# A change to a kernel

A Trainium2 kernel in raw Bass. Each change is traced through the code before it is run; then its result is given, and at the end why.

## The inputs

From the reference program:

~~~python
kernel_name = 'mk_vit_tower_d1_tok_img768_r4_e442e7'
~~~

The reference program's inputs, by name, type and shape:

~~~text
x: float32 [64, 3, 224, 224]
L0_tok_W: float32 [192, 768]
L0_tok_b: float32 [192]
L0_attn_qkv_w: float32 [576, 192]
L0_attn_qkv_b: float32 [576]
L0_attn_ln_g: float32 [192]
L0_attn_ln_b: float32 [192]
L0_ffn_W1: float32 [8, 768, 192]
L0_ffn_b1: float32 [8, 768]
L0_ffn_W2: float32 [8, 192, 768]
L0_ffn_b2: float32 [8, 192]
L0_ffn_Wr1: float32 [192, 192]
L0_ffn_br1: float32 [192]
L0_ffn_Wr2: float32 [8, 192]
L0_ffn_br2: float32 [8]
~~~

## The kernel

This version passes the check below. Parts that the changes do not touch are left out, as marked.

~~~python
from contextlib import ExitStack
import concourse.bass as bass
from concourse import mybir
F32 = mybir.dt.float32
F16 = mybir.dt.float16
BF16 = mybir.dt.bfloat16
U32 = mybir.dt.uint32
I32 = mybir.dt.int32
U16 = mybir.dt.uint16
ALU = mybir.AluOpType
ACT = mybir.ActivationFunctionType
AX = mybir.AxisListType
P = 128
IMAGES = 64
TOKENS = 196
DIM = 192
HI = DIM - P
# ... lines 18 to 24 left out
HALF = TOKENS // 2
# ... lines 26 to 39 left out
BODY_PAIRS = 2
BODY_STEPS = BODY_PAIRS * STEPS
BODIES = PAIRS // BODY_PAIRS
DRAIN = 3
EXPERTS = 8
HIDDEN = 768
FCH = HIDDEN // P
GT = 256
GTILES = GT // P
ROWS_ALL = IMAGES * TOKENS
FGROUPS = ROWS_ALL // GT
T = 512
TJ = T // P
NT = (2 * ROWS_ALL + EXPERTS * (T - 1)) // T
CAP = ROWS_ALL
XROW = 2 * DIM
TAIL = 8
ROW = XROW + 16
# ... lines 58 to 63 stand in the diff
    if not isinstance(value, int) or value > 0:
        eng.wait_ge(sem, value)
class Step:
    def __init__(self, body, kk, ahead):
        k = kk + ahead
        self.s = body * BODY_STEPS + k
        self.pair = body * BODY_PAIRS + k // STEPS
        self.there = not isinstance(body, int) or 0 <= self.s < ALL_STEPS
        self.q = (k // STEPS) % 2
        self.odd = k % 2
        self.group = k % GROUPS
        self.image = (k // GROUPS) % PAIR
        self.first = k % STEPS == 0
        self.before = body + (k // STEPS) // 2
class Pair:
    def __init__(self, body, kk, ahead):
        k = kk // STEPS + ahead
        self.u = body * BODY_PAIRS + k
        self.there = not isinstance(body, int) or 0 <= self.u < PAIRS
        self.q = k % 2
        self.before = body + k // 2
# ... lines 85 to 93 left out
def attention_phase(nc, x_t, w_tok, w_qk_a, w_qk_b, w_v_a, w_v_b, b_tok, b_qk, b_v, ln_cols, row_consts, ident_in,
                    h_dram, att_dram):
    ctx = ExitStack()
    with ctx:
        def sb(name, shape, dt=F32):
            return ctx.enter_context(nc.sbuf_tensor(name, shape, dt))
        def ps(name, shape, dt=F32):
            return ctx.enter_context(nc.psum_tensor(name, shape, dt))
        def sem(name):
            return ctx.enter_context(nc.semaphore(name))
# ... lines 104 to 113 left out
        wqk_bl = sb("wqk_bl", [HI, 2 * GROUPS, P], BF16)
# ... lines 115 to 117 left out
        wv_bl = sb("wv_bl", [HI, DIM], BF16)
# ... lines 119 to 124 left out
        ident = sb("ident", [P, P])
# ... lines 126 to 169 left out
        consts_set = sem("consts_set")
# ... lines 171 to 209 left out
        LOADS = [(wqk_a, w_qk_a), (wqk_b, w_qk_b), (wv_a, w_v_a), (wv_b, w_v_b), (btok, b_tok),
                 (bqk, b_qk), (bv, b_v), (lnc, ln_cols), (rowc, row_consts), (ident, ident_in)]
# ... lines 212 to 217 left out
        CONSTS = 10 + 2 + 8
        block = ctx.enter_context(nc.Block())
        @block.sync
        def _(sp):
            def load_x(pr):
                if pr.there:
                    if not isinstance(pr.u, int) or pr.u >= 2:
                        sp.wait_ge(p_ready[1], patch_uses(pr.u - 2))
                    sp.dma_start(x_buf[pr.q][:], x_t[bass.ds(pr.u, 1)].rearrange("o p c n -> (o p) c n")
# ... lines 227 to 240 left out
            def rows(dram, pr):
                return dram[bass.ds(pr.u, 1)].rearrange("o c p e -> p (o c) e")
# ... lines 243 to 276 left out
        def _(pe):
# ... lines 278 to 301 left out
            def transpose_xn(pr, n):
                if pr.there:
                    if n == 0:
                        pe.wait_ge(xn_ready, pr.u + 1)
                    bank, ready = claim(pr, n)
                    for c in range(TILES):
                        last = nc.tensor.transpose(bank[:, c * HALF:(c + 1) * HALF], xn[:, c, n, :],
                                                   ident[0:HALF, 0:HALF])
                    last.then_inc(ready, 1)
            def project_qk(pr, i):
                if pr.there:
                    if i == 0:
                        pe.wait_ge(x_split, 4 * (pr.u + 1))
                    bank, ready = claim(pr, 2 + i)
                    out = bank[:, 0:COLS]
# ... lines 317 to 320 left out
                    nc.tensor.matmul(out, wqk_bl[:, i, :], x_b[0:HI, :], start=False, stop=True).then_inc(ready, 1)
            def project_v(pr, im, tiles):
# ... lines 323 to 327 left out
                if pr.there:
                    for c in tiles:
# ... lines 330 to 336 left out
                        last = nc.tensor.matmul(out, x_b[0:HI, tokens], wv_bl[:], start=False, stop=True)
                    if c == 1:
                        last.then_inc(p_ready[im], 1)
            def transpose_back(st):
                if st.there:
# ... lines 342 to 344 left out
                    for u in range(2):
                        last = nc.tensor.transpose(m_bank[0:HALF, u * P:(u + 1) * P],
                                                   mixed[st.odd][:, u * HALF:(u + 1) * HALF], ident[:])
                    last.then_inc(back_ready, 1)
# ... lines 349 to 351 left out
            def scores(st, heads):
                if st.there:
# ... lines 354 to 356 left out
                    for hh in heads:
                        head = HG * st.group + hh
                        wait(pe, max_ready, HG * st.s + hh - 1)
                        for u in range(2):
                            last = nc.tensor.matmul(s_bank[hh % 2][0:HALF, u, 0:TOKENS],
# ... lines 362 to 364 left out
                        last.then_inc(s_ready, 1)
            def scores_less_max(st, heads):
                if st.there:
                    if heads[0] == 0:
                        pe.wait_ge(max_rows_ready, st.s + 1)
                    for hh in heads:
                        head = HG * st.group + hh
                        wait(pe, probs_ready, HG * st.s + hh - 1)
                        for v in range(2):
                            out = t_bank[hh % 2][0:HALF, v, 0:TOKENS]
                            last = nc.tensor.matmul(out, k_stack[st.q][:, head, head_cols(st, v)],
                                                    q_stack[st.q][:, head, head_cols(st)], start=True, stop=True)
                        last.then_inc(t_ready, 1)
            def mix(st):
                if st.there:
# ... lines 380 to 383 left out
                    for v in range(2):
                        for hh in range(HG):
                            last = nc.tensor.matmul(o_bank[32 * hh:32 * hh + 32, 0:TOKENS],
                                                    v_buf[st.q][:, 2 * st.image + v, HG * st.group + hh, :],
                                                    probs[st.odd][:, hh, v, :], start=(v == 0), stop=(v == 1))
                    last.then_inc(o_ready, 1)
            def transpose_max(st):
                if st.there:
                    pe.wait_ge(max_parts_ready, st.s + 1)
                    wait(pe, att_ready, st.s - 2)
                    for u in range(2):
                        last = nc.tensor.transpose(max_tr[:, u, 0:HALF], max_parts[st.odd][:, u, :],
                                                   ident16[0:HALF, 0:HALF])
                    last.then_inc(max_tr_ready, 1)
# ... lines 398 to 424 left out
            def fill_pipeline():
                first, second = Pair(0, 0, 0), Pair(0, 0, 1)
                for pr in (first, second):
# ... lines 428 to 430 left out
                    if pr is first:
                        pe.wait_ge(weights_in, 16 * len(LOADS))
                        pe.wait_ge(consts_set, CONSTS)
# ... lines 434 to 457 left out
        def _(dve):
# ... lines 459 to 471 left out
            for i in range(2):
                nc.vector.memset(v_buf[i][:], 0.0).then_inc(consts_set, 1)
                nc.vector.memset(max_parts[i][:], 0.0).then_inc(consts_set, 1)
            nc.vector.memset(padded[:], 0.0).then_inc(consts_set, 1)
            nc.vector.memset(minus_half[:], -0.5).then_inc(consts_set, 1)
            nc.vector.memset(one_eps[:], 1.0 + EPS).then_inc(consts_set, 1)
            nc.vector.memset(eps_sq[:], EPS * EPS).then_inc(consts_set, 1)
            dve.wait_ge(consts_set, 8)
            for i in range(2):
                nc.vector.memset(v_buf[i][:, :, :, HEAD_DIM:HEAD_DIM + 1], 1.0).then_inc(consts_set, 1)
            dve.wait_ge(weights_in, 16 * len(LOADS))
            nc.vector.tensor_scalar(bq_scaled[:], bqk[:, 0:GROUPS], rowc[:, 0:1], None, ALU.mult
                                    ).then_inc(consts_set, 1)
            nc.vector.tensor_copy(ident16[:], ident[:]).then_inc(consts_set, 1)
            parts = ((wqk_a, wqk_ah, wqk_al, P), (wqk_b, wqk_bh, wqk_bl, HI), (wv_a, wv_ah, wv_al, P),
                     (wv_b, wv_bh, wv_bl, HI))
            for whole, high, low, n in parts:
                nc.vector.tensor_copy(high[:], whole[:]).then_inc(consts_set, 1)
            dve.wait_ge(consts_set, CONSTS - 4)
            for whole, high, low, n in parts:
                nc.vector.tensor_tensor(low[:], whole[0:n], high[0:n], ALU.subtract).then_inc(consts_set, 1)
# ... lines 493 to 550 left out
            def split_low(pr):
                if pr.there:
                    dve.wait_ge(x_high, 2 * (pr.u + 1))
                    nc.vector.tensor_tensor(x_al[:], xt_a[:], x_ah[:], ALU.subtract).then_inc(x_split, 2)
                    nc.vector.tensor_tensor(x_b[HI:P, :], xt_b[HI:P, :], x_b[HI:P, :], ALU.subtract
# ... lines 556 to 623 left out
        def _(act):
            def high_patches(pr, tile):
                if pr.there:
# ... lines 627 to 631 left out
                    nc.scalar.copy(x_hi[:, :, cols], x_buf[pr.q][:, :, cols]).then_inc(x_hi_ready, 1)
# ... lines 633 to 635 left out
            for i in range(2):
                for hh in range(HG):
                    nc.scalar.copy(k_stack[i][PARTS:STACK, hh::HG, :],
                                   rowc[PARTS:STACK, 2 + hh:3 + hh].unsqueeze(2).to_broadcast(
                                       [STACK - PARTS, GROUPS, COLS])).then_inc(max_weights_set, 1)
            act.wait_ge(consts_set, CONSTS)
# ... lines 642 to 649 left out
            def copy_mixed(st):
                if st.there:
                    act.wait_ge(o_ready, st.s + 1)
                    wait(act, back_ready, st.s - 1)
                    nc.scalar.copy(mixed[st.odd][:], o_bank[:, 0:TOKENS]).then_inc(mixed_ready, 1)
            def copy_max_rows(st):
                if st.there:
# ... lines 657 to 661 left out
                    nc.scalar.copy(out, max_tr[PARTS:STACK, :, 0:HALF].unsqueeze(1)
# ... lines 663 to 669 left out
            def split_high(pr):
                if pr.there:
                    act.wait_ge(xt_a_ready, pr.u + 1)
                    nc.scalar.copy(x_ah[:], xt_a[:]).then_inc(x_high, 1)
                    act.wait_ge(xt_b_ready, pr.u + 1)
                    nc.scalar.copy(x_b[:], xt_b[:]).then_inc(x_high, 1)
# ... lines 676 to 689 left out
            def take_high(pr, which):
                if pr.there:
# ... lines 692 to 695 left out
                    nc.scalar.copy(qk_hi[:, tiles, :], qk[:, tiles, :]).then_inc(hi_ready, 1)
# ... lines 697 to 741 left out
        def _(pool):
# ... lines 743 to 753 left out
            def layernorm(pr):
                if pr.there:
# ... lines 756 to 761 left out
                    for n, f0, c0, nf in ((0, 0, 0, P), (1, P, 0, HI), (1, P, HI, HI)):
# ... lines 763 to 787 left out
            def step(body, kk):
                k = kk % STEPS
                if kk == -1:
                    first = Pair(0, 0, 0)
                    split_patches(first)
                    pool.wait_ge(consts_set, CONSTS)
# ... lines 794 to 813 left out
def expert_phase(nc, h_dram, att_dram, w1_a, w1_b, w2, b1, wr1_a, wr1_b, br1, wr2_a, wr2_b, br2, b2, expert_ids,
                 ident_in, packed, slots, total_rows, out):
    ctx = ExitStack()
    with ctx:
        def sb(name, shape, dt=F32):
            return ctx.enter_context(nc.sbuf_tensor(name, shape, dt))
        def ps(name, shape, dt=F32):
            return ctx.enter_context(nc.psum_tensor(name, shape, dt))
        def sem(name):
            return ctx.enter_context(nc.semaphore(name))
        stage_a = [sb(f"stage_a{i}", [P, HIDDEN]) for i in range(2)]
        stage_m = [sb(f"stage_m{i}", [P, HIDDEN]) for i in range(2)]
        stage_n = [sb(f"stage_n{i}", [P, HIDDEN]) for i in range(2)]
        stage_2 = [sb(f"stage_2{i}", [P, FCH * DIM]) for i in range(2)]
        pack = [sb(f"pack{i}", [P, PACK], BF16) for i in range(2)]
        b1_rows = sb("b1_rows", [EXPERTS * FCH, P])
        b1_rest = [sb(f"b1_rest{i}", [EXPERTS * FCH, P]) for i in range(2)]
        b1_split = sb("b1_split", [EXPERTS * FCH, 3, P], BF16)
# ... lines 832 to 835 left out
        r1_b = sb("r1_b", [HI, DIM])
        r1_bias = sb("r1_bias", [P, 2])
        r2_a = sb("r2_a", [P, EXPERTS])
        r2_b = sb("r2_b", [HI, EXPERTS])
        r2_bias = sb("r2_bias", [P, GTILES, EXPERTS])
        ids = sb("ids", [P, EXPERTS])
        ident = sb("ident2", [P, P])
# ... lines 843 to 846 left out
        before = sb("before", [P, P], BF16)
# ... lines 848 to 856 left out
        row = [sb(f"row{i}", [P, GTILES, ROW], BF16) for i in range(RING)]
# ... lines 858 to 876 left out
        tiles_i = sb("tiles_i", [P, EXPERTS], I32)
        tiles_s = sb("tiles_s", [P, EXPERTS], I32)
        scan = [sb(f"scan{i}", [P, 4 + EXPERTS]) for i in range(4)]
        tile_no = sb("tile_no", [P, NT])
        row_no = sb("row_no", [P, TJ])
        dummy_no = sb("dummy_no", [P, TJ])
        past = sb("past", [P, NT, EXPERTS])
        past_tiles = sb("past_tiles", [P, NT, EXPERTS])
        expert_f = sb("expert_f", [P, NT])
        start_f = sb("start_f", [P, NT])
        local = sb("local", [P, NT])
        is_expert = sb("is_expert", [P, NT, EXPERTS])
        count_f = sb("count_f", [P, NT])
        wanted = sb("wanted", [P, NT])
        latest = sb("latest", [P, NT])
        offset = sb("offset", [P, NT])
        low_row = sb("low_row", [P, NT])
        high_row = sb("high_row", [P, NT])
        expert_c = sb("expert_c", [P, NT])
        above = sb("above", [P, NT, TJ])
        below = sb("below", [P, NT, TJ])
        blank = sb("blank", [P, TJ * ROW], U16)
        expert_i = sb("expert_i", [P, NT], I32)
        base_i = sb("base_i", [P, NT], I32)
        valid = sb("valid", [P, NT, TJ])
# ... lines 902 to 911 stand in the diff
        dest = [sb(f"dest{i}", [P, TJ], I32) for i in range(2)]
        mh = [sb(f"mh{i}", [P, T], BF16) for i in range(MID)]
        ml = [sb(f"ml{i}", [P, T], BF16) for i in range(MID)]
        y_out = [sb(f"y_out{i}", [P, TJ, DIM]) for i in range(2)]
        bank = [ps(f"bank{i}", [P, 512]) for i in range(8)]
        x_bank = [bank[i].rearrange("p (b n) -> p b n", b=2) for i in range(2)]
        r_bank = [bank[2 + i].rearrange("p (b n) -> p b n", b=2) for i in range(2)]
        score_bank = [bank[4 + i][:, 0:GTILES * EXPERTS].rearrange("p (j e) -> p j e", j=GTILES) for i in range(2)]
# ... lines 920 to 925 stand in the diff
        bias_split = sem("bias_split")
        bias_stored = sem("bias_stored")
        stage_in = [sem(f"stage_in{i}") for i in range(2)]
        w_hi_ready = sem("w_hi_ready")
        w1_lo_ready = sem("w1_lo_ready")
        w2_lo_ready = sem("w2_lo_ready")
        pack_stored = [sem(f"pack_stored{i}") for i in range(2)]
        consts_set = sem("consts_set2")
        masks_set = sem("masks_set")
        rows_in = [sem(f"rows_in{i}") for i in range(2)]
        y_ready = sem("y_ready")
        y_stored = [sem(f"y_stored{i}") for i in range(2)]
        stats_ready = sem("stats_ready2")
        meanvar_ready = sem("meanvar_ready2")
        var_ready = sem("var_ready2")
        rstd_ready = sem("rstd_ready2")
        xn_ready = sem("xn_ready2")
        hi_ready = sem("hi_ready2")
        lo_ready = sem("lo_ready2")
        token_ready = sem("token_ready")
        xt_ps_ready = sem("xt_ps_ready")
        xt_ready = sem("xt_ready")
        r1_ready = sem("r1_ready")
        rh_ready = sem("rh_ready")
        score_ps_ready = sem("score_ps_ready")
        routed = sem("routed")
        expd_ready = sem("expd_ready")
        gates_ready = sem("gates_ready")
        place_ps_ready = sem("place_ps_ready")
        placed = sem("placed")
        blank_set = sem("blank_set")
# ... lines 957 to 966 stand in the diff
        ml_ready = sem("ml_ready")
        used = sem("used")
        evicted = sem("evicted")
        added = sem("added")
# ... lines 971 to 977 stand in the diff
        PLAN = 29
        def groups(*stages):
            return [(g, stage) for g, stage in stages if 0 <= g < FGROUPS]
        def split_at(it):
            return it // 5 if it % 5 == 2 and it // 5 < EXPERTS else None
        block = ctx.enter_context(nc.Block())
        def by_tokens(dram):
            return dram[0:ROWS_ALL].rearrange("(g t) e -> g t e", t=GT)
        def rows(dram, g):
            return dram[g:g + 1].rearrange("o (p j) e -> p (o j) e", p=P)
        @block.sync
        def _(sp):
            def load_rows(g):
                if g < FGROUPS:
                    wait(sp, y_ready, g - 1)
                    sp.dma_start(h_in[g % 2][:], rows(h_dram, g)).then_inc(rows_in[g % 2], 16)
                    sp.dma_start(a_in[g % 2][:], rows(att_dram, g)).then_inc(rows_in[g % 2], 16)
            def store_rows(g):
                sp.wait_ge(y_ready, g + 1)
                sp.dma_start(rows(by_tokens(total_rows), g), y_buf[g % 2][:]).then_inc(y_stored[g % 2], 16)
            def load_expert(e):
# ... lines 999 to 1004 left out
                sp.dma_start(stage_m[i][0:HI], w1_b[0:HI, e]).then_inc(stage_in[i], 16)
                sp.dma_start(stage_m[i][HI:P], w1_a[0:HI, e]).then_inc(stage_in[i], 16)
                sp.dma_start(stage_n[i][0:HI], w1_a[HI:P, e]).then_inc(stage_in[i], 16)
                sp.dma_start(stage_n[i][HI:P], w1_b[HI:P, e]).then_inc(stage_in[i], 16)
                sp.dma_start(stage_2[i][:], w2[:, e].rearrange("p c n -> p (c n)")).then_inc(stage_in[i], 16)
            def store_expert(e):
# ... lines 1011 to 1014 left out
                sp.wait_ge(consts_set, CONSTS)
# ... lines 1016 to 1018 left out
            for e in range(EXPERTS):
                sp.dma_start(slots[e * CAP:e * CAP + T].rearrange("(p j) c -> p (j c)", p=P), blank[:]
# ... lines 1021 to 1027 left out
            load_expert(1)
            for g in range(FGROUPS):
                store_rows(g)
                load_rows(g + 2)
                e = split_at(g - 1)
                if e is not None:
                    store_expert(e)
                    if e + 2 < EXPERTS:
                        load_expert(e + 2)
            sp.wait_ge(pack_stored[0], 16 * EXPERTS // 2)
            sp.wait_ge(pack_stored[1], 16 * EXPERTS // 2)
            sp.wait_ge(bias_split, 10)
            for e in range(EXPERTS):
                sp.dma_start(packed[e, HI:HI + 3, 4 * HIDDEN:5 * HIDDEN].rearrange("r (c f) -> c r f", c=FCH),
                             b1_split[FCH * e:FCH * (e + 1)]).then_inc(bias_stored, 16)
            sp.dma_start(packed[:, 0:3, PACK - DIM:PACK], b2_split[:]).then_inc(bias_stored, 16)
            sp.wait_ge(bias_stored, 16 * (EXPERTS + 1))
            for s in range(RING):
# ... lines 1046 to 1061 stand in the diff
            sp.wait_ge(copied, 16)
        @block.tensor
        def _(pe):
            pe.wait_ge(small_in, 16 * len(SMALL))
            def transpose_x(g):
                q = g % 2
                pe.wait_ge(xn_ready, g + 1)
                wait(pe, xt_ready, g - 1)
                for j in range(GTILES):
                    nc.tensor.transpose(x_bank[q][:, 0, j * P:(j + 1) * P], xn[q][:, j, 0:P], ident[:])
                for j in range(GTILES):
                    last = nc.tensor.transpose(x_bank[q][0:HI, 1, j * P:(j + 1) * P], xn[q][:, j, P:DIM], ident[:])
                last.then_inc(xt_ps_ready, 1)
            def router_hidden(g):
                q = g % 2
                pe.wait_ge(xt_ready, g + 1)
                wait(pe, rh_ready, 2 * (g - 1))
                for b, (f0, nf) in enumerate(((0, P), (P, HI))):
                    nc.tensor.matmul(r_bank[q][0:nf, b, :], r1_a[:, f0:f0 + nf], xt[q][:, 0, :], start=True, stop=False)
                    last = nc.tensor.matmul(r_bank[q][0:nf, b, :], r1_b[:, f0:f0 + nf], xt[q][0:HI, 1, :], start=False,
                                            stop=True)
                last.then_inc(r1_ready, 1)
            def router_scores(g):
# ... lines 1085 to 1087 left out
                for j in range(GTILES):
                    cols = slice(j * P, (j + 1) * P)
                    nc.tensor.matmul(score_bank[q][:, j, :], rh[q][:, 0, cols], r2_a[:], start=True, stop=False)
                    last = nc.tensor.matmul(score_bank[q][:, j, :], rh[q][0:HI, 1, cols], r2_b[:], start=False,
                                            stop=True)
                last.then_inc(score_ps_ready, 1)
            def count(g):
                q = g % 2
                if g == 0:
                    pe.wait_ge(consts_set, CONSTS)
                    pe.wait_ge(masks_set, 1)
                pe.wait_ge(routed, ROUTE * (g + 1))
                wait(pe, placed, PLACE * (g - 2) + 2)
                nc.tensor.matmul(place_bank[q][:, 0, :], before[:], chosen[q][:, 0, :], start=True, stop=True)
                nc.tensor.matmul(place_bank[q][:, 1, :], before[:], chosen[q][:, 1, :], start=True, stop=False)
                nc.tensor.matmul(place_bank[q][:, 1, :], ones[:], chosen[q][:, 0, :], start=False, stop=True)
                nc.tensor.matmul(place_bank[q][:, 2, :], ones[:], chosen[q][:, 0, :], start=True, stop=False)
                nc.tensor.matmul(place_bank[q][:, 2, :], ones[:], chosen[q][:, 1, :], start=False, stop=True
                                 ).then_inc(place_ps_ready, 1)
            for it in range(FGROUPS + 3):
# ... lines 1108 to 1124 stand in the diff
                nc.tensor.matmul(o, w(3), xT[q][:, 0, :], start=False, stop=False)
# ... lines 1126 to 1132 stand in the diff
                high = wst[q][:, 5 * HIDDEN + c * DIM:5 * HIDDEN + (c + 1) * DIM]
                low = wst[q][:, 5 * HIDDEN + (FCH + c) * DIM:5 * HIDDEN + (FCH + c + 1) * DIM]
                for j in range(TJ):
                    cols = slice(j * P, (j + 1) * P)
                    o = y_bank[j // 2][:, j % 2, 0:DIM]
                    nc.tensor.matmul(o, mh[n % MID][:, cols], high, start=(c == 0 and j % 2 == 0), stop=False,
                                     skip_group_check=True)
                    nc.tensor.matmul(o, mh[n % MID][:, cols], low, start=False, stop=False, skip_group_check=True)
                    last = nc.tensor.matmul(o, ml[n % MID][:, cols], high, start=False, stop=False,
                                            skip_group_check=True)
                if c == FCH - 1:
                    for j in range(TJ):
# ... lines 1145 to 1155 stand in the diff
            for s in range(RING):
                nc.vector.memset(row[s][:], 0.0).then_inc(consts_set, 1)
            for i in range(2):
                nc.vector.memset(xe[i][HI:HI + 3, :], 1.0).then_inc(consts_set, 1)
                nc.vector.memset(pack[i][:, 4 * HIDDEN:5 * HIDDEN], 0.0).then_inc(consts_set, 1)
                nc.vector.memset(pack[i][:, PACK - DIM:PACK], 0.0).then_inc(consts_set, 1)
            nc.vector.memset(minus_half[:], -0.5).then_inc(consts_set, 1)
            nc.vector.memset(eps[:], EPS).then_inc(consts_set, 1)
            nc.vector.memset(ones[:], 1.0).then_inc(consts_set, 1)
            nc.vector.memset(three[:], 0.0).then_inc(consts_set, 1)
            for s in range(4):
                nc.vector.memset(scan[s][:, 0:4], 0.0)
            dve.wait_ge(consts_set, 14)
            nc.vector.memset(three[0:3, :], 1.0).then_inc(consts_set, 1)
            def bias_split_op(ins, n):
                ins.then_inc(bias_split, 1)
                dve.wait_ge(bias_split, n)
            dve.wait_ge(b1_in, 16)
            bias_split_op(nc.vector.tensor_copy(b1_split[:, 0], b1_rows[:]), 1)
            bias_split_op(nc.vector.tensor_tensor(b1_rest[0][:], b1_rows[:], b1_split[:, 0], ALU.subtract), 2)
            bias_split_op(nc.vector.tensor_copy(b1_split[:, 1], b1_rest[0][:]), 3)
            bias_split_op(nc.vector.tensor_tensor(b1_rest[1][:], b1_rest[0][:], b1_split[:, 1], ALU.subtract), 4)
            bias_split_op(nc.vector.tensor_copy(b1_split[:, 2], b1_rest[1][:]), 5)
            dve.wait_ge(b2_in, 16)
            bias_split_op(nc.vector.tensor_copy(b2_split[:, 0], b2_rows[:]), 6)
            bias_split_op(nc.vector.tensor_tensor(b2_rest[0][:], b2_rows[:], b2_split[:, 0], ALU.subtract), 7)
            bias_split_op(nc.vector.tensor_copy(b2_split[:, 1], b2_rest[0][:]), 8)
            bias_split_op(nc.vector.tensor_tensor(b2_rest[1][:], b2_rest[0][:], b2_split[:, 1], ALU.subtract), 9)
# ... lines 1184 to 1190 stand in the diff
                i = e % 2
                dve.wait_ge(w_hi_ready, 4 * (e + 1))
                nc.vector.tensor_tensor(pack[i][:, 3 * HIDDEN:4 * HIDDEN], stage_a[i][:], pack[i][:, 0:HIDDEN],
                                        ALU.subtract).then_inc(w1_lo_ready, 1)
                nc.vector.tensor_tensor(pack[i][0:HI, 4 * HIDDEN:5 * HIDDEN], stage_m[i][0:HI],
                                        pack[i][0:HI, HIDDEN:2 * HIDDEN], ALU.subtract).then_inc(w1_lo_ready, 1)
            def statistics(g):
                dve.wait_ge(y_ready, g + 1)
                for j in range(GTILES):
                    nc.vector.bn_stats(stats[:, j, :], y_buf[g % 2][:, j, :]).then_inc(stats_ready, 1)
                dve.wait_ge(stats_ready, GTILES * (g + 1))
                wait(dve, rstd_ready, g)
                nc.vector.memset(spacer[:], 0.0)
                for j in range(GTILES):
                    nc.vector.bn_aggr(meanvar[:, j, :], stats[:, j, :]).then_inc(meanvar_ready, 1)
            def layernorm(g):
                q = g % 2
                dve.wait_ge(rstd_ready, g + 1)
# ... lines 1209 to 1211 left out
                for j in range(GTILES):
                    last = nc.vector.tensor_scalar(xn[q][:, j, :], y_buf[q][:, j, :], meanvar[:, j, 0:1],
                                                   rstd[:, j:j + 1], ALU.subtract, ALU.mult)
                last.then_inc(xn_ready, 1)
            def take_low(g):
                q = g % 2
                dve.wait_ge(hi_ready, g + 1)
                nc.vector.tensor_tensor(row[g % RING][:, :, DIM:XROW], xn[q][:], row[g % RING][:, :, 0:DIM], ALU.subtract
                                        ).then_inc(lo_ready, 1)
            def route(g):
# ... lines 1222 to 1236 left out
                nc.vector.tensor_copy(row[g % RING][:, :, XROW + 2:XROW + 4].bitcast(F32), top_at[:, :, 0:1]
# ... lines 1238 to 1247 left out
            def gates(g):
# ... lines 1249 to 1254 left out
                other = row[g % RING][:, :, XROW + 6:XROW + 8].bitcast(F32).rearrange("p j o -> p (j o)")
                more = row[g % RING][:, :, XROW + 4:XROW + 6].bitcast(F32).rearrange("p j o -> p (j o)")
# ... lines 1257 to 1288 left out
            step(nc.vector.tensor_scalar(tiles_i[:], counts[:], float(T - 1), None, ALU.add))
# ... lines 1290 to 1298 left out
            shape = [P, NT, EXPERTS]
# ... lines 1300 to 1314 left out
            step(nc.vector.tensor_scalar(wanted[:], local[:], float(T), None, ALU.mult))
            step(nc.vector.tensor_scalar(expert_c[:], expert_f[:], float(EXPERTS - 1), None, ALU.min))
            dve.wait_ge(plan, 17)
            step(nc.vector.tensor_scalar(latest[:], count_f[:], float(T), 0.0, ALU.subtract, ALU.max))
# ... lines 1319 to 1325 left out
            dve.wait_ge(plan, 23)
            shape = [P, NT, TJ]
            numbers = row_no[:].unsqueeze(1).to_broadcast(shape)
            step(nc.vector.tensor_tensor(above[:], numbers, low_row[:].unsqueeze(2).to_broadcast(shape), ALU.is_ge))
            step(nc.vector.tensor_tensor(below[:], numbers, high_row[:].unsqueeze(2).to_broadcast(shape), ALU.is_lt))
            dve.wait_ge(plan, 25)
            step(nc.vector.tensor_tensor(valid[:], above[:], below[:], ALU.mult))
            dve.wait_ge(plan, 26)
            step(nc.vector.tensor_scalar(keep[:], valid[:], -1.0, None, ALU.mult))
            step(nc.vector.tensor_scalar(unused[:], valid[:], -1.0, 1.0, ALU.mult, ALU.add))
            dve.wait_ge(plan, 28)
            step(nc.vector.tensor_tensor(instead[:], unused[:], dummy_no[:].unsqueeze(1).to_broadcast(shape),
                                         ALU.mult))
            dve.wait_ge(plan, PLAN)
            def take_low_mid(n):
                dve.wait_ge(mh_ready, n + 1)
                wait(dve, used, n - MID + 1)
                nc.vector.scalar_tensor_tensor(ml[n % MID][:], mid_bank[n % MID][:], 0.0, mh[n % MID][:],
# ... lines 1344 to 1352 stand in the diff
                nc.vector.tensor_tensor(kept[:], token[:, :, 0], keep[:, i, :], ALU.bitwise_and).then_inc(gate_step, 1)
                dve.wait_ge(gate_step, 4 * i + 2)
                nc.vector.tensor_tensor(gate[q][:], gate_m[:], words[:, :, 3], ALU.add).then_inc(gate_step, 1)
                nc.vector.tensor_tensor(dest[q][:], kept[:], instead[:, i, :], ALU.bitwise_or).then_inc(gate_step, 1)
            def evict(i):
                q = i % 2
                dve.wait_ge(used, FCH * (i + 1))
                dve.wait_ge(gate_step, 4 * (i + 1))
                for j in (2, 3):
                    nc.vector.tensor_scalar(y_out[q][:, j, :], y_bank[j // 2][:, j % 2, 0:DIM], gate[q][:, j:j + 1],
                                            None, ALU.mult).then_inc(evicted, 1)
            for n in range(FCH * NT + LAG):
                i, c = n // FCH, n % FCH
                if n < FCH * NT:
                    take_low_mid(n)
                    if c == 3:
                        tile_gates(i)
                if c == LAG - 1 and i > 0:
                    evict(i - 1)
        @block.scalar
        def _(act):
            act.wait_ge(consts_set, CONSTS)
            def split_high(e):
# ... lines 1376 to 1378 left out
                nc.scalar.copy(pack[i][:, 0:HIDDEN], stage_a[i][:]).then_inc(w_hi_ready, 1)
                nc.scalar.copy(pack[i][:, HIDDEN:2 * HIDDEN], stage_m[i][:]).then_inc(w_hi_ready, 1)
                nc.scalar.copy(pack[i][:, 2 * HIDDEN:3 * HIDDEN], stage_n[i][:]).then_inc(w_hi_ready, 1)
                nc.scalar.copy(pack[i][:, 5 * HIDDEN:5 * HIDDEN + FCH * DIM], stage_2[i][:]).then_inc(w_hi_ready, 1)
            def take_high(g):
# ... lines 1384 to 1386 left out
                nc.scalar.copy(row[g % RING][:, :, 0:DIM], xn[q][:]).then_inc(hi_ready, 1)
            def take_xt(g):
# ... lines 1389 to 1391 left out
                nc.scalar.copy(xt[q][:, 0, :], x_bank[q][:, 0, :])
                nc.scalar.copy(xt[q][0:HI, 1, :], x_bank[q][0:HI, 1, :]).then_inc(xt_ready, 1)
            def router_relu(g):
                q = g % 2
                act.wait_ge(r1_ready, g + 1)
                wait(act, score_ps_ready, g - 1)
                for b, nf in enumerate((P, HI)):
                    nc.scalar.activation(rh[q][0:nf, b, :], r_bank[q][0:nf, b, :], ACT.Relu,
                                         bias=r1_bias[0:nf, b:b + 1]).then_inc(rh_ready, 1)
            def exponentials(g):
                q = g % 2
                act.wait_ge(routed, ROUTE * g + 4)
                wait(act, gates_ready, GATES * (g - 1))
                nc.scalar.activation(expd[q][:], gap[q][:], ACT.Exp).then_inc(expd_ready, 1)
            act.wait_ge(small_in, 16 * len(SMALL))
            for it in range(FGROUPS + 3):
                for g, stage in groups((it - 1, exponentials), (it, take_high), (it, take_xt), (it, router_relu)):
                    stage(g)
                e = split_at(it)
                if e is not None:
                    split_high(e)
            act.wait_ge(plan, PLAN)
            def take_high_mid(n):
# ... lines 1415 to 1420 stand in the diff
                act.wait_ge(gate_step, 4 * (i + 1))
                wait(act, added, 16 * TJ * (i - 1))
# ... lines 1423 to 1434 stand in the diff
            nc.gpsimd.affine_select(before[:], ones[:], [[1, P]], ALU.is_gt, 0.0, base=0, channel_multiplier=-1
# ... lines 1436 to 1442 stand in the diff
            pool.wait_ge(consts_set, CONSTS)
            def sum_rows(g):
                q = g % 2
                pool.wait_ge(rows_in[q], 32 * (g // 2 + 1))
                wait(pool, y_stored[q], 16 * (g // 2))
                wait(pool, xn_ready, g - 1)
                nc.gpsimd.tensor_tensor(y_buf[q][:], h_in[q][:], a_in[q][:], ALU.add).then_inc(y_ready, 1)
            def inverse_deviation(g):
                pool.wait_ge(meanvar_ready, GTILES * (g + 1))
                nc.gpsimd.tensor_tensor(var_eps[:], meanvar[:, :, 1], eps[:], ALU.add).then_inc(var_ready, 1)
                pool.wait_ge(var_ready, g + 1)
                wait(pool, xn_ready, g)
                nc.gpsimd.tensor_tensor(rstd[:], var_eps[:], minus_half[:], ALU.pow).then_inc(rstd_ready, 1)
            def number_tokens(g):
                q = g % 2
                wait(pool, sent[g % RING], 64 * (g // RING))
                nc.gpsimd.iota(row[g % RING][:, :, XROW:XROW + 2].bitcast(I32), [[1, GTILES], [0, 1]], base=GT * g,
                               channel_multiplier=GTILES).then_inc(token_ready, 1)
            def send(g):
# ... lines 1462 to 1467 left out
                    pool.wait_ge(blanked, 16 * EXPERTS)
                for j in range(GTILES):
                    for k in range(2):
                        nc.gpsimd.indirect_dma_start(
                            out=slots, out_offset=bass.IndirectOffsetOnAxis(ap=spot[g % RING][:, j, k:k + 1], axis=0),
                            in_=row[g % RING][:, j, :].bitcast(U16), in_offset=None).then_inc(sent[g % RING], 16)
            def split_low(e):
                i = e % 2
                pool.wait_ge(w_hi_ready, 4 * (e + 1))
                nc.gpsimd.tensor_tensor(pack[i][:, 5 * HIDDEN + FCH * DIM:PACK - DIM], stage_2[i][:],
                                        pack[i][:, 5 * HIDDEN:5 * HIDDEN + FCH * DIM], ALU.subtract
                                        ).then_inc(w2_lo_ready, 1)
            sum_rows(0)
            for it in range(FGROUPS + 3):
                for g, stage in groups((it, inverse_deviation), (it + 1, sum_rows), (it, number_tokens),
                                       (it - 2, send)):
                    stage(g)
                e = split_at(it)
# ... lines 1486 to 1496 stand in the diff
                pool.wait_ge(gate_step, 4 * (i + 1))
                if i == 0:
                    pool.wait_ge(y_stored[0], 16 * ((FGROUPS + 1) // 2))
                    pool.wait_ge(y_stored[1], 16 * (FGROUPS // 2))
                wait(pool, added, 16 * TJ * i)
                for j in range(TJ):
                    nc.gpsimd.indirect_dma_start(
                        out=total_rows,
# ... lines 1505 to 1514 stand in the diff
    h_rows = nc.dram_tensor("h_rows", (PAIRS, TILES, HALF, DIM), F32).ap()
    att_rows = nc.dram_tensor("att_rows", (PAIRS, TILES, HALF, DIM), F32).ap()
    packed = nc.dram_tensor("packed", (EXPERTS, P, PACK), BF16).ap()
    slots = nc.dram_tensor("slots", (EXPERTS * CAP, ROW), U16).ap()
    sums = nc.dram_tensor("sums", (ROWS_ALL + T, DIM), F32).ap()
    attention_phase(nc, x_t, w_tok, w_qk_a, w_qk_b, w_v_a, w_v_b, b_tok, b_qk, b_v, ln_cols, row_consts, ident,
                    h_rows, att_rows)
    def by_group(t):
        return t.rearrange("u c p e -> (u c p) e").rearrange("(g t) e -> g t e", t=GT)
    expert_phase(nc, by_group(h_rows), by_group(att_rows), w1_a, w1_b, w2, b1, wr1_a, wr1_b, br1, wr2_a, wr2_b, br2, b2,
                 expert_ids, ident, packed, slots, sums, out)
def layout(x, L0_tok_W, L0_tok_b, L0_attn_qkv_w, L0_attn_qkv_b, L0_attn_ln_g, L0_attn_ln_b, L0_ffn_W1, L0_ffn_b1,
           L0_ffn_W2, L0_ffn_b2, L0_ffn_Wr1, L0_ffn_br1, L0_ffn_Wr2, L0_ffn_br2):
    import numpy as np
    x = np.asarray(x).reshape(IMAGES, 3, 14, 16, 14, 16).transpose(0, 1, 2, 4, 5, 3)
    x = x.reshape(PAIRS, COLS, PCH, P).transpose(0, 3, 2, 1)
    order = np.arange(2 * DIM).reshape(2 * GROUPS, HG, 1, HEAD_DIM)
    order = np.broadcast_to(order, (2 * GROUPS, HG, 2, HEAD_DIM)).reshape(2 * GROUPS, P)
    qkv_w, qkv_b = np.asarray(L0_attn_qkv_w), np.asarray(L0_attn_qkv_b)
    w_qk = qkv_w[order].transpose(2, 0, 1)
    w_v = qkv_w[2 * DIM:].T
# ... lines 1536 to 1544 left out
    w2 = np.asarray(L0_ffn_W2).reshape(EXPERTS, DIM, FCH, P).transpose(3, 0, 2, 1)
    wr1, wr2 = np.asarray(L0_ffn_Wr1).T, np.asarray(L0_ffn_Wr2).T
    br1 = np.asarray(L0_ffn_br1)
    return {
        "x_t": x,
        "w_tok": np.asarray(L0_tok_W).T.reshape(PCH, P, DIM).transpose(1, 0, 2),
# ... lines 1551 to 1553 left out
        "b_qk": qkv_b[order].T,
        "b_v": np.tile(qkv_b[2 * DIM:], (HALF, 1)),
        "ln_cols": ln_cols, "row_consts": row_consts, "ident": np.eye(P, dtype=np.float32),
        "w1_a": w1[:P], "w1_b": np.concatenate([w1[P:], w1[P:]]), "w2": w2,
        "b1": np.asarray(L0_ffn_b1).reshape(EXPERTS * FCH, P),
# ... lines 1559 to 1580 left out
~~~

## The check

Each version is built for the chip and then run in the instruction-level simulator with its race detector on. The run must end, and the outputs must be finite and agree with the reference within bounds. A version can fail by a data race, a semaphore race, a deadlock, NaN or inf, wrong values, a read of memory that it has not written, or a refusal by the build. The simulator fills memory that was never written with NaN and refuses most reads of bytes that still belong to an earlier tile.

## Change 1, to the kernel above

~~~diff
--- before.py
+++ after.py
@@ -58,6 +58,7 @@
 PACK = 5 * HIDDEN + 2 * FCH * DIM + DIM
 RING = 4
 LAG = 2
+DEEP = 3
 MID = 4
 GATE_BLOCKS = 3
 def wait(eng, sem, value):
@@ -902,10 +903,11 @@
         keep = sb("keep", [P, NT, TJ], I32)
         unused = sb("unused", [P, NT, TJ])
         instead = sb("instead", [P, NT, TJ], I32)
-        wst = [sb(f"wst{i}", [P, PACK], BF16) for i in range(2)]
+        wst = [sb(f"wst{i}", [P, PACK], BF16) for i in range(DEEP)]
+        xr = [sb(f"xr{i}", [P, TJ, ROW], BF16) for i in range(DEEP)]
+        ident_b = sb("ident_b", [P, P], BF16)
         xT = [sb(f"xT{i}", [P, 3, T], BF16) for i in range(2)]
         xe = [sb(f"xe{i}", [HI + 3, T], BF16) for i in range(2)]
-        tail = [sb(f"tail{i}", [P, TJ, TAIL], U16) for i in range(2)]
         gate_m = sb("gate_m", [P, TJ])
         gate = [sb(f"gate{i}", [P, TJ]) for i in range(2)]
         kept = sb("kept", [P, TJ], I32)
@@ -920,6 +922,7 @@
         place_bank = [bank[6 + i][:, 0:3 * EXPERTS].rearrange("p (j e) -> p j e", j=3) for i in range(2)]
         mid_bank = bank[0:4]
         y_bank = [bank[4 + i].rearrange("p (j n) -> p j n", j=2) for i in range(2)]
+        tr_bank = [bank[6 + b][:, 0:T // 2].bitcast(BF16) for b in range(2)]
         small_in = sem("small_in")
         b1_in = sem("b1_in")
         b2_in = sem("b2_in")
@@ -957,10 +960,10 @@
         blanked = sem("blanked")
         sent = [sem(f"sent{i}") for i in range(RING)]
         plan = sem("plan")
-        w_in = [sem(f"w_in{i}") for i in range(2)]
-        xT_in = [sem(f"xT_in{i}") for i in range(2)]
-        tail_in = [sem(f"tail_in{i}") for i in range(2)]
-        xe_ready = sem("xe_ready")
+        w_in = [sem(f"w_in{i}") for i in range(DEEP)]
+        xr_in = [sem(f"xr_in{i}") for i in range(DEEP)]
+        tr_ready = sem("tr_ready")
+        xT_ready = sem("xT_ready")
         gate_step = sem("gate_step")
         mid_ready = sem("mid_ready")
         mh_ready = sem("mh_ready")
@@ -971,7 +974,7 @@
         copied = sem("copied")
         SMALL = [(r1_a, wr1_a), (r1_b, wr1_b), (r1_bias, br1), (r2_a, wr2_a), (r2_b, wr2_b), (r2_bias, br2),
                  (ids, expert_ids), (ident, ident_in)]
-        CONSTS = 17
+        CONSTS = 18
         ROUTE = 10
         GATES = 4
         PLACE = 5
@@ -1046,16 +1049,15 @@
                 sp.wait_ge(sent[s], 64 * ((FGROUPS - s + RING - 1) // RING))
             sp.wait_ge(plan, PLAN)
             for i in range(NT):
-                q = i % 2
+                q = i % DEEP
                 e = sp.value_load(expert_i[0:1, i:i + 1], min_val=0, max_val=EXPERTS - 1)
                 at = sp.value_load(base_i[0:1, i:i + 1], min_val=0, max_val=EXPERTS * CAP - T)
-                wait(sp, used, FCH * (i - 1))
+                wait(sp, used, FCH * (i - DEEP + 1))
                 sp.dma_start(wst[q][:], packed[bass.ds(e, 1)].rearrange("o p n -> p (o n)")).then_inc(w_in[q], 16)
-                wait(sp, xe_ready, i - 1)
-                sp.dma_start_transpose(xT[q][:].bitcast(U16), slots[bass.ds(at, T), 0:XROW]).then_inc(xT_in[q], 16)
-                wait(sp, gate_step, 4 * (i - 1))
-                sp.dma_start(tail[q][:], slots[bass.ds(at, T), XROW:XROW + TAIL].rearrange("(j p) c -> p j c", p=P)
-                             ).then_inc(tail_in[q], 16)
+                wait(sp, tr_ready, 3 * (i - DEEP + 1))
+                wait(sp, gate_step, 4 * (i - DEEP + 1))
+                sp.dma_start(xr[q][:].bitcast(U16), slots[bass.ds(at, T)].rearrange("(p j) c -> p j c", p=P)
+                             ).then_inc(xr_in[q], 16)
             sp.wait_ge(added, 16 * TJ * NT)
             sp.dma_start(out.rearrange("(a b) e -> a (b e)", b=16),
                          total_rows[0:ROWS_ALL].rearrange("(a b) e -> a (b e)", b=16)).then_inc(copied, 16)
@@ -1108,17 +1110,26 @@
                 for g, stage in groups((it - 2, count), (it - 1, router_scores), (it, transpose_x), (it, router_hidden)):
                     stage(g)
             pe.wait_ge(plan, PLAN)
+            def transpose_rows(i, b):
+                if i < NT:
+                    q = i % DEEP
+                    if b == 0:
+                        pe.wait_ge(xr_in[q], 16 * (i // DEEP + 1))
+                    wait(pe, xT_ready, 4 * i + (0, 0, 1)[b])
+                    for j in range(TJ):
+                        last = nc.tensor.transpose(tr_bank[b % 2][:, j * P:(j + 1) * P], xr[q][:, j, b * P:(b + 1) * P],
+                                                   ident_b[:])
+                    last.then_inc(tr_ready, 1)
             def hidden(n):
                 i, c = n // FCH, n % FCH
-                q = i % 2
+                q, wq = i % 2, i % DEEP
                 if c == 0:
-                    pe.wait_ge(w_in[q], 16 * (i // 2 + 1))
-                    pe.wait_ge(xT_in[q], 16 * (i // 2 + 1))
-                    pe.wait_ge(xe_ready, i + 1)
+                    pe.wait_ge(w_in[wq], 16 * (i // DEEP + 1))
+                    pe.wait_ge(xT_ready, 4 * (i + 1))
                 wait(pe, ml_ready, n - MID + 1)
                 o = mid_bank[n % MID][:]
                 def w(b, k=P):
-                    return wst[q][0:k, b * HIDDEN + c * P:b * HIDDEN + (c + 1) * P]
+                    return wst[wq][0:k, b * HIDDEN + c * P:b * HIDDEN + (c + 1) * P]
                 nc.tensor.matmul(o, w(0), xT[q][:, 0, :], start=True, stop=False)
                 nc.tensor.matmul(o, w(1), xT[q][:, 1, :], start=False, stop=False)
                 nc.tensor.matmul(o, w(2), xT[q][:, 2, :], start=False, stop=False)
@@ -1126,7 +1137,7 @@
                 nc.tensor.matmul(o, w(4, HI + 3), xe[q][:], start=False, stop=True).then_inc(mid_ready, 1)
             def project(n):
                 i, c = n // FCH, n % FCH
-                q = i % 2
+                q = i % DEEP
                 pe.wait_ge(ml_ready, n + 1)
                 if c == 0:
                     wait(pe, evicted, TJ * i)
@@ -1145,11 +1156,16 @@
                         last = nc.tensor.matmul(y_bank[j // 2][:, j % 2, 0:DIM], three[:], wst[q][:, PACK - DIM:PACK],
                                                 start=False, stop=True, skip_group_check=True)
                 last.then_inc(used, 1)
+            for b in range(3):
+                transpose_rows(0, b)
             for n in range(FCH * NT + LAG):
                 if n < FCH * NT:
                     hidden(n)
                 if n >= LAG:
                     project(n - LAG)
+                i, c = n // FCH, n % FCH
+                if 2 <= c < 5:
+                    transpose_rows(i + 1, c - 2)
         @block.vector
         def _(dve):
             nc.vector.memset(blank[:], 0).then_inc(blank_set, 1)
@@ -1184,7 +1200,8 @@
             bias_split_op(nc.vector.tensor_copy(b2_split[:, 2], b2_rest[1][:]), 10)
             dve.wait_ge(small_in, 16 * len(SMALL))
             nc.vector.tensor_scalar(first_slot[:], ids[:], float(CAP), None, ALU.mult).then_inc(consts_set, 1)
-            dve.wait_ge(consts_set, 16)
+            nc.vector.tensor_copy(ident_b[:], ident[:]).then_inc(consts_set, 1)
+            dve.wait_ge(consts_set, 17)
             nc.vector.tensor_copy(carry[:], first_slot[:]).then_inc(consts_set, 1)
             dve.wait_ge(consts_set, CONSTS)
             def split_low(e):
@@ -1344,9 +1361,9 @@
                                                ALU.max, ALU.subtract).then_inc(ml_ready, 1)
             def tile_gates(i):
                 q = i % 2
-                words = tail[q][:].rearrange("p j c -> p (j c)").bitcast(F32).rearrange("p (j c) -> p j c", j=TJ)
-                token = tail[q][:].rearrange("p j c -> p (j c)").bitcast(I32).rearrange("p (j c) -> p j c", j=TJ)
-                dve.wait_ge(tail_in[q], 16 * (i // 2 + 1))
+                tail = xr[i % DEEP][:, :, XROW:XROW + TAIL]
+                words, token = tail.bitcast(F32), tail.bitcast(I32)
+                dve.wait_ge(xr_in[i % DEEP], 16 * (i // DEEP + 1))
                 wait(dve, added, 16 * TJ * (i - 1))
                 nc.vector.scalar_tensor_tensor(gate_m[:], words[:, :, 1], expert_f[:, i:i + 1], words[:, :, 2],
                                                ALU.is_equal, ALU.mult).then_inc(gate_step, 1)
@@ -1415,6 +1432,15 @@
                 act.wait_ge(mid_ready, n + 1)
                 wait(act, used, n - MID + 1)
                 nc.scalar.activation(mh[n % MID][:], mid_bank[n % MID][:], ACT.Relu).then_inc(mh_ready, 1)
+            def take_rows(i, b):
+                if i < NT:
+                    q = i % 2
+                    act.wait_ge(tr_ready, 3 * i + b + 1)
+                    if b == 0:
+                        wait(act, mid_ready, FCH * (i - 1))
+                    nc.scalar.copy(xT[q][:, b, :], tr_bank[b % 2]).then_inc(xT_ready, 1)
+                    if b == 1:
+                        nc.scalar.copy(xe[q][0:HI, :], tr_bank[b % 2][0:HI]).then_inc(xT_ready, 1)
             def evict(i):
                 q = i % 2
                 act.wait_ge(used, FCH * (i + 1))
@@ -1423,12 +1449,16 @@
                 for j in (0, 1):
                     nc.scalar.mul(y_out[q][:, j, :], y_bank[j // 2][:, j % 2, 0:DIM], gate[q][:, j:j + 1]
                                   ).then_inc(evicted, 1)
+            for b in range(3):
+                take_rows(0, b)
             for n in range(FCH * NT + LAG):
                 i, c = n // FCH, n % FCH
                 if n < FCH * NT:
                     take_high_mid(n)
                 if c == LAG - 1 and i > 0:
                     evict(i - 1)
+                if c >= 3:
+                    take_rows(i + 1, c - 3)
         @block.gpsimd
         def _(pool):
             pool.wait_ge(consts_set, 14)
@@ -1436,7 +1466,7 @@
                                     ).then_inc(masks_set, 1)
             nc.gpsimd.iota(tile_no[:], [[1, NT]], base=0, channel_multiplier=0,
                            allow_small_or_imprecise_dtypes=True).then_inc(masks_set, 1)
-            nc.gpsimd.iota(row_no[:], [[P, TJ]], base=0, channel_multiplier=1,
+            nc.gpsimd.iota(row_no[:], [[1, TJ]], base=0, channel_multiplier=TJ,
                            allow_small_or_imprecise_dtypes=True).then_inc(masks_set, 1)
             nc.gpsimd.iota(dummy_no[:], [[P, TJ]], base=ROWS_ALL, channel_multiplier=1,
                            allow_small_or_imprecise_dtypes=True).then_inc(masks_set, 1)
@@ -1486,11 +1516,6 @@
                 if e is not None:
                     split_low(e)
             nc.gpsimd.memset(spacer[:], 0.0).then_inc(masks_set, 1)
-            def copy_edge(i):
-                q = i % 2
-                pool.wait_ge(xT_in[q], 16 * (i // 2 + 1))
-                wait(pool, used, FCH * (i - 1))
-                nc.gpsimd.tensor_copy(xe[q][0:HI, :], xT[q][0:HI, 1, :]).then_inc(xe_ready, 1)
             def add_rows(i):
                 q = i % 2
                 pool.wait_ge(evicted, TJ * (i + 1))
@@ -1505,10 +1530,7 @@
                         out_offset=bass.IndirectOffsetOnAxis(ap=dest[q][:, j:j + 1].bitcast(U32), axis=0),
                         in_=y_out[q][:, j, :], in_offset=None, compute_op=ALU.add).then_inc(added, 16)
             pool.wait_ge(plan, PLAN)
-            copy_edge(0)
             for i in range(NT):
-                if i + 1 < NT:
-                    copy_edge(i + 1)
                 add_rows(i)
 def build(nc, x_t, w_tok, w_qk_a, w_qk_b, w_v_a, w_v_b, b_tok, b_qk, b_v, ln_cols, row_consts, ident, w1_a, w1_b, w2, b1,
           wr1_a, wr1_b, br1, wr2_a, wr2_b, br2, b2, expert_ids, out):
~~~

### Trace

1. Hunks in order.
- `DEEP = 3` is added.
- `wst` grows to 3 slots; `xr` (3 × [128, 4, 400] bf16) and `ident_b` are new; `tail` goes.
- `tr_bank[b]` is a bf16 view of fp32 columns 0:256 of `bank[6]` and `bank[7]`.
- `w_in` grows to 3; `xr_in`, `tr_ready`, `xT_ready` replace `xT_in`, `tail_in`, `xe_ready`.
- Expert-phase `CONSTS` goes from 17 to 18.
- SP loads `xr[i % 3]` plainly with `(p j)`; the waits use `DEEP`.
- PE gains `transpose_rows`; `hidden` waits on `xT_ready`.
- `project` indexes `wst` by `i % DEEP`.
- The PE loop calls `transpose_rows(i + 1, c - 2)` at c = 2, 3, 4.
- DVE writes `ident_b` and waits on `consts_set` 17.
- `tile_gates` reads the tail from `xr`.
- ACT gains `take_rows`, called at c = 3, 4, 5.
- The `row_no` iota becomes 4p + j.
- Pool loses `copy_edge`.

2. `consts_set` count. DVE increments: 4 `row`, 6 `xe`/`pack`, then `minus_half`, `eps`, `ones`, `three` make 14. `three[0:3]` is 15, `first_slot` 16, `ident_b` 17, `carry` 18. The wait for 17 comes before `carry` is issued, so it needs `first_slot` complete. `ident_b` reads `ident` after `dve.wait_ge(small_in, ...)`. PE waits `consts_set >= CONSTS` in `count(0)`, long before the first `transpose_rows`, so `ident_b` is written by then.

3. Space. PACK = 3840 + 2304 + 192 = 6336 bf16, so the third `wst` adds 12672 B per partition. `xr` adds 3 × 3200 = 9600 B, `ident_b` 256 B, and `tail` frees 128 B: about 22 KiB more. Large printed buffers: staging 27648, `pack` 25344, `wst` 38016, `xT` 6144, `xe` 2048, `row` 6400, `blank` 3200, `mh`/`ml` 8192, `y_out` 6144, `xr` 9600, plan arrays with NT = 56 roughly 13000. That is about 145 KiB against about 208 KiB usable. Some allocations are left out, so the total cannot be formed.

4. Operands. `tr_bank` is [128, 512] bf16, 1 KiB inside one bank. Each transpose takes [128, 128] bf16 with a bf16 identity and writes 128 columns at offset 128j. The Trainium skill, PSUM — Partial Sum Buffer, states that a transpose writes the input dtype uncast, and that a 2-byte transpose lands correctly where runs are unit-step, of even length and start on a 4-byte boundary; these do. ACT reads PSUM bf16 and writes SBUF bf16. The tail slice starts at byte 768 with a j step of 800 B, both multiples of 4, so the fp32 and int32 views are aligned.

5. `xT_ready` arithmetic. ACT increments per tile i: b0 gives 4i+1, b1 gives 4i+2 (`xT`) and 4i+3 (`xe`), b2 gives 4i+4. PE waits `4 * i + (0, 0, 1)[b]`.
- b0 overwrites bank 6, last read by b2 of tile i−1, count 4i. The wait is 4i.
- b1 overwrites bank 7, last read by the `xe` copy of tile i−1, count 4i−1. The wait 4i covers it.
- b2 overwrites bank 6, read by b0 of tile i, count 4i+1. The wait is 4i+1.
The ScalarE queue is strict FIFO and is the only producer, so each value names one copy. ACT waits `tr_ready >= 3i+b+1` before reading. At tile 55, the waits are 220, 220, 221 and `hidden` needs 224, the final count.

6. Do banks 6 and 7 collide with `place_bank`? PE and ACT both wait `plan >= PLAN` first. DVE produces `plan` after its group loop, where the `place_bank` readers sit; those reading lines are left out. `mid_bank` (0–3) and `y_bank` (4–5) are separate banks.

7. Can ACT overwrite `xT[q]` or `xe[q]` while `hidden` of tile i−2 reads them? `wait(act, mid_ready, FCH * (i - 1))` requires the six `hidden` calls of tile i−2; for i = 2 that is 6. The increment rides on the last matmul, and matmuls complete in program order. The b1 and b2 copies follow on the same queue. `xe[HI:HI+3]` keeps its memset ones. The waits removed with `copy_edge` (`xT_in`, `used`) are replaced by `tr_ready` and this line.

8. Slot reuse on SP. For i = 3, slot 0 waits `used >= 6`, `tr_ready >= 3`, `gate_step >= 4`: all of tile 0's `project`, transposes and gate ops. `hidden` of tile 0 precedes the last `project` of tile 0 on PE. For i ≤ 2 the values are ≤ 0 and are skipped. For i = 55 (slot 1, tile 52) the waits are 318, 159, 212. Each slot semaphore has one DMA in flight, and readers wait 16·(i//3+1). The DMA reads `slots` after the `sent` waits.

9. Deadlock? PE order for tile i: at c = 2, b0 of tile i+1 needs `xr_in` and `xT_ready >= 4i+4`, already passed in `hidden(6i)`. `xr` for tile i+1 needs only tile i−2 finished, and `wst` before it the same. ACT at c = 3 runs `take_high_mid(6i+3)`, which needs `mid_ready` 6i+4, then `take_rows(i+1, 0)`. PE issues `hidden(6i+3)`, `project(6i+1)`, b1, `hidden(6i+4)`, `project(6i+2)`, then b2 waiting for 4(i+1)+1; that copy depends only on earlier PE work. `hidden(6i+5)` follows, ACT takes b2 at c = 5, and `hidden(6i+6)` waits for it. In the prologue b2 waits for 1, which ACT's first copy gives. At i = 55 both helpers skip tile 56. No cycle forms.

10. Layout. `xr[p, j]` is row at + 4p + j. The transpose puts it in column 128j + p of `xT[:, b]`, with features b·128 onward, the same three 128-feature blocks of XROW = 384 as before. `project` takes `cols` j, so output partition p of block j is row 4p + j. The gate and token words come from the same `xr[p, j]`, and `row_no` = 4p + j now matches for `valid`. `dummy_no` still gives 512 distinct rows from `ROWS_ALL`.

11. New bytes read. The load now spans columns 392:400 too. `send` writes whole `row[...]` lines of ROW, memset to 0 first, and `blank` covers ROW columns of the first T rows per expert. The rows addressed, `at` to `at + T`, are unchanged. The transposes read only columns 0:384, so the raw tail words never pass through PE.

12. Weighing. No race, cycle or index mismatch was found in the printed lines. The riskiest new access is b2's overwrite of bank 6 while the b0 copy may still read it, closed by `wait(pe, xT_ready, 4 * i + (0, 0, 1)[b])`. Remaining uncertainty lies in the incomplete SBUF total and the unprinted `place_bank` readers. The version is expected to pass.

Verdict before the run: it passes the check (chance of passing: 80 in 100).

### Result

The version passed the check. It also gave the right result on a Trainium2 chip.

## Why change 1 passed

A near version failed with a data race:

~~~text
PsumBankConflict: PSUM bank conflict (core 0): Activation READ(bank6) and the earlier PE WRITE(bank6) both use PSUM bank 6, partitions 0-31, and nothing orders them: the earlier instruction is PE instruction #10377 and engine Activation is only synchronized with PE instructions through #10373.
Prior Instruction I-8787 :  PE Matmult out=[dt.bfloat16@bank6_set+896:[[1024, 128], [1, 128]]] in=[dt.bfloat16@ident_b_set:[[128, 128], [1, 128]], dt.bfloat16@xr0_set+1328:[[1600, 128], [1, 128]]] start_tensor_calc=True stop_tensor_calc=True is_transpose=True tile_size=(128, 128) tile_position=(0, 0)  update:S[tr_ready]++1
[cut]
~~~

From that version to this one:

~~~diff
--- before.py
+++ after.py
@@ -923,5 +923,5 @@
         mid_bank = bank[0:4]
         y_bank = [bank[4 + i].rearrange("p (j n) -> p j n", j=2) for i in range(2)]
-        tr_bank = [bank[6 + b // 2][:, (b % 2) * 256:(b % 2 + 1) * 256].bitcast(BF16) for b in range(3)]
+        tr_bank = [bank[6 + b][:, 0:T // 2].bitcast(BF16) for b in range(2)]
         small_in = sem("small_in")
         b1_in = sem("b1_in")
@@ -1116,7 +1116,7 @@
                     if b == 0:
                         pe.wait_ge(xr_in[q], 16 * (i // DEEP + 1))
-                    wait(pe, xT_ready, 4 * (i - 1) + (1, 3, 4)[b] if i else 0)
+                    wait(pe, xT_ready, 4 * i + (0, 0, 1)[b])
                     for j in range(TJ):
-                        last = nc.tensor.transpose(tr_bank[b][:, j * P:(j + 1) * P], xr[q][:, j, b * P:(b + 1) * P],
+                        last = nc.tensor.transpose(tr_bank[b % 2][:, j * P:(j + 1) * P], xr[q][:, j, b * P:(b + 1) * P],
                                                    ident_b[:])
                     last.then_inc(tr_ready, 1)
@@ -1439,7 +1439,7 @@
                     if b == 0:
                         wait(act, mid_ready, FCH * (i - 1))
-                    nc.scalar.copy(xT[q][:, b, :], tr_bank[b]).then_inc(xT_ready, 1)
+                    nc.scalar.copy(xT[q][:, b, :], tr_bank[b % 2]).then_inc(xT_ready, 1)
                     if b == 1:
-                        nc.scalar.copy(xe[q][0:HI, :], tr_bank[b][0:HI]).then_inc(xT_ready, 1)
+                        nc.scalar.copy(xe[q][0:HI, :], tr_bank[b % 2][0:HI]).then_inc(xT_ready, 1)
             def evict(i):
                 q = i % 2
~~~

The most fragile place is the hand-over of the transposed rows through PSUM. The Trainium skill, PSUM — Partial Sum Buffer, gives the rule: two engines must be kept apart per bank and quadrant, and disjoint columns of one bank still collide.

The near version put b0 and b1 in the two halves of bank 6. For tile 0 its wait `4 * (i - 1) + (1, 3, 4)[b] if i else 0` is 0, so PE ran b1 straight after b0, while ACT's b0 copy had waited for `tr_ready` 1 only. The message matches. I-8787 writes `bank6_set+896`: the upper half starts at bf16 column 512, and 3·128 more gives j = 3. It reads `xr0_set+1328` = 3·400 + 128, so b = 1. ACT is synchronized through #10373, four instructions before #10377, which is the end of b0. The reader's own line is cut, but the b1 copies wait for `tr_ready` 2, which comes from #10377 itself, so the read of bank 6 that is synchronized only through b0 is the b0 copy. On later tiles b1 waited only for 4i−1, leaving the same gap.

Here `tr_bank[b % 2]` sends b1 to bank 7. Bank 6 is reused by b2 only after `wait(pe, xT_ready, 4 * i + (0, 0, 1)[b])` sees 4i+1, the b0 copy of the same tile. The next tile's b0 waits for 4i+4, the b2 copy.

The trace in hindsight. Step 5 decided it: each transpose's wait on `xT_ready` was matched to the last ScalarE read of that bank (4i, 4i, 4i+1; 220, 220, 221 at tile 55). One figure in step 3 is off: its terms add to 145736 B, which is about 142 KiB and not 145 KiB; the margin it argued for stands. Step 3 rested on left-out allocations and a rough figure for the plan arrays; the build accepted the kernel, so the space doubt is settled. Step 6 rested on the left-out `place_bank` readers; the race detector reported nothing there. Step 11 rested on the rows addressed being unchanged and on `send` and `blank` writing whole ROW lines; the wider load raised no read fault. The b0/b1 pair that broke the near version was closed by the bank mapping in step 5 without being named as the risk.

To carry over. When PE results are staged in PSUM for ScalarE to copy out while PE writes the next block, map every view to its bank. Check that each write waits for the last read of that bank, not merely of its own columns, including on the first trip where waits may drop to zero.
